# A change to a kernel

A Trainium2 kernel in raw Bass. Each change is traced through the code before it is run; then its result is given, and at the end why.

## The inputs

From the reference program:

~~~python
kernel_name = 'mk_xattn_ffn_d2_seqx_r8_a045a7'
~~~

The reference program's inputs, by name, type and shape:

~~~text
x: float32 [4, 256, 512]
ctx_4096: float32 [4, 1601, 512]
L0_xattn_Wq: float32 [512, 4096]
L0_xattn_Wk: float32 [512, 512]
L0_xattn_Wv: float32 [512, 512]
L0_xattn_Wo: float32 [4096, 512]
L0_ffn_gate_w: float32 [513, 3]
L0_ffn_gate_b: float32 [3]
L0_ffn_w1: float32 [3, 512, 512]
L0_ffn_b1: float32 [3, 512]
L0_ffn_w2: float32 [3, 512, 512]
L0_ffn_b2: float32 [3, 512]
L1_xattn_Wq_w: float32 [512, 512]
L1_xattn_Wq_b: float32 [512]
L1_xattn_Wk_w: float32 [512, 512]
L1_xattn_Wk_b: float32 [512]
L1_xattn_fn_w: float32 [512]
L1_xattn_qn_w: float32 [512]
L1_xattn_kn_w: float32 [512]
L1_ffn_gate_w: float32 [16, 512]
L1_ffn_w_gate_up: float32 [16, 256, 512]
L1_ffn_w_down: float32 [16, 512, 128]
L1_ffn_shared_w_gate_up: float32 [1024, 512]
L1_ffn_shared_w_down: float32 [512, 512]
~~~

## The kernel

This version passes the check below. Parts that the changes do not touch are left out, as marked.

~~~python
import math
from contextlib import ExitStack
import concourse.bass as bass
from concourse import mybir
F32 = mybir.dt.float32
F32R = mybir.dt.float32r
ALU = mybir.AluOpType
ACT = mybir.ActivationFunctionType
AX = mybir.AxisListType
P = 128
def new_semaphore(nc, held, name):
    held.append(nc.alloc_semaphore(name=name))
    return held[-1]
PRIMED = 1
def prime(nc, semaphores):
    for semaphore in semaphores:
        nc.gpsimd.sem_inc(semaphore, PRIMED)
# ... lines 18 to 21 left out
def tile_statistics(dve, stats, x_tile, tile, done):
    dve.bn_stats(stats[:, bass.ds(tile, 1), :].rearrange("p a s -> p (a s)"), x_tile).then_inc(done, 1)
# ... lines 24 to 27 left out
        sem = lambda n: new_semaphore(nc, held, f"{name}_{n}")
# ... lines 29 to 49 left out
                pool.wait_ge(zeroed, 1)
                pool.affine_select(out=ident[:, :], in_=ident[:, :], compare_op=ALU.not_equal, fill=1.0,
                                   base=0, pattern=[[-1, P]], channel_multiplier=1).then_inc(constants_ready, 1)
        if prefetch is not None:
            block.sync(prefetch)
        @block.vector
        def _(dve):
            if x_loaded:
                for t in range(tiles):
                    dve.wait_ge(x_loaded[t], 16)
                    dve.bn_stats(stats[:, t, :], x_res[:, t, :]).then_inc(stats_done, 1)
            for t in range(tiles):
                if x_loaded:
                    dve.wait_ge(stats_done, t + 1)
                dve.bn_aggr(mean_var[:, t, :], stats[:, t, :]).then_inc(mean_done, 1)
            dve.wait_ge(mean_done, tiles)
            dve.tensor_scalar(var_eps[:, :], mean_var[:, :, 1], eps, None, ALU.add).then_inc(var_done, 1)
            dve.wait_ge(deviation_done, 1)
            dve.reciprocal(inverse[:, :], deviation[:, :]).then_inc(inverse_done, 1)
            dve.wait_ge(inverse_done, 1)
            dve.scalar_tensor_tensor(shift[:, :], mean_var[:, :, 0], -1.0, inverse[:, :], ALU.mult, ALU.mult).then_inc(shift_done, 1)
            for t in range(0, tiles, 2):
                dve.tensor_scalar(xn[:, t, :], x_res[:, t, :], mean_var[:, t, 0:1], inverse[:, t:t + 1],
                                  ALU.subtract, ALU.mult).then_inc(normed, 1)
        @block.scalar
        def _(act):
            act.wait_ge(var_done, 1)
            act.activation(deviation[:, :], var_eps[:, :], ACT.Sqrt).then_inc(deviation_done, 1)
            act.wait_ge(shift_done, 1)
            for t in range(1, tiles, 2):
                act.activation(xn[:, t, :], x_res[:, t, :], ACT.Identity, scale=inverse[:, t:t + 1],
                               bias=shift[:, t:t + 1]).then_inc(normed, 1)
def grouped_attention_block(nc, held, x, ctx_in, wq, wk, wv, wo, x_res, xn, stats, ident, ones):
    B, CTX, D = ctx_in.shape
    TOK = x_res.shape[1] * P // B
    QT = TOK // P
    DC = D // P
    HD = P
    KVH = wk.shape[1] // HD
    HPG = wq.shape[1] // HD // KVH
    HEADS = KVH * HPG
    KEYS = TOK + CTX
    WIDTH = KEYS + KEYS % 2
    KT = -(-KEYS // P)
    LAST = KEYS - (KT - 1) * P
    BANK = 512
    CHUNKS = [(c, min(BANK, WIDTH - c)) for c in range(0, WIDTH, BANK)]
    HALVES = [(0, 2 * BANK), (2 * BANK, KEYS)]
    LAT = TOK // P
    STAGES = 4
    SCALE = 1.0 / math.sqrt(HD)
    SQ = 32
    RUNS = P // SQ
    RUN = 480
    BLOCKS = RUN // SQ
    RUN_KEYS = [min(RUN, KEYS - RUN * c) for c in range(RUNS)]
    block_rows = lambda k: max(SQ * c + min(SQ, n - SQ * k) for c, n in enumerate(RUN_KEYS) if n > SQ * k)
    PAIRS = -(-BLOCKS // 2)
    pair_blocks = lambda p: min(2, BLOCKS - 2 * p)
    VG = -(-BLOCKS // 4)
    VPIECES = [(4 * q, 4, P) for q in range(VG - 1)] + [(k, 1, block_rows(k)) for k in range(4 * (VG - 1), BLOCKS)]
    VP = len(VPIECES)
    PT_RING, HL_RING = 4, 4
    SLOTS, TURNS, PROBS = PT_RING, 16, 4
    rows_of = lambda k: LAST if k == KT - 1 else P
    assert QT == 2 and len(CHUNKS) == 4 and HPG == 8 and RUN_KEYS == [480, 480, 480, 417] and PAIRS == 8
    assert [block_rows(k) for k in range(BLOCKS)] == [P] * 13 + [97, 96] and HL_RING == PT_RING
    with ExitStack() as ctx:
        sb = lambda n, s, d=F32: ctx.enter_context(nc.sbuf_tensor(f"a_{n}", s, d))
        sem = lambda n: new_semaphore(nc, held, f"a_{n}")
        TILES = x_res.shape[1]
        mean_var, var_eps = sb("mean_var", [P, TILES, 2]), sb("var_eps", [P, TILES])
        deviation, inverse = sb("deviation", [P, TILES]), sb("inverse", [P, TILES])
        stages = sb("stage", [P, STAGES, D])
        stage = [stages[:, i, :] for i in range(STAGES)]
        v_t = stages[:, :, :].rearrange("p s d -> p (s d)")[:, 0:BLOCKS * HD].rearrange("p (k d) -> p k d", k=BLOCKS)
        hid_hi, hid_lo = sb("hid_hi", [P, DC, WIDTH], F32R), sb("hid_lo", [P, DC, WIDTH], F32R)
        k_hi, k_lo = sb("k_hi", [P, WIDTH], F32R), sb("k_lo", [P, WIDTH], F32R)
        v_hi, v_lo = sb("v_hi", [P, BLOCKS, HD], F32R), sb("v_lo", [P, BLOCKS, HD], F32R)
        probs = [sb(f"probs{j}", [P, KEYS]) for j in range(QT)]
# ... lines 130 to 135 stand in the diff
        wkv_raw = sb("wkv_raw", [P, DC, HD])
        wkv_hi, wkv_lo = sb("wkv_hi", [P, DC, HD], F32R), sb("wkv_lo", [P, DC, HD], F32R)
        wq_raw, wo_raw = sb("wq_raw", [P, DC, HD]), sb("wo_raw", [P, D])
        wq_hi, wq_lo = sb("wq_hi", [P, DC, HD], F32R), sb("wq_lo", [P, DC, HD], F32R)
        wo_hi, wo_lo = sb("wo_hi", [P, D], F32R), sb("wo_lo", [P, D], F32R)
        inv_wide, o_scaled = sb("inv_wide", [P, TOK]), sb("o_scaled", [P, TOK])
        o_hi, o_lo = sb("o_hi", [P, TOK], F32R), sb("o_lo", [P, TOK], F32R)
        half_max, neg_max = sb("half_max", [P, 2]), sb("neg_max", [P, QT])
        half_sum, row_sum, row_inv = sb("half_sum", [P, 2, QT, 2]), sb("row_sum", [P, QT]), sb("row_inv", [P, QT])
        ps_s = ctx.enter_context(nc.psum_tensor("a_ps_s", [P, 4, BANK], F32))
        ps_y = ctx.enter_context(nc.psum_tensor("a_ps_y", [P, QT, BANK], F32))
        ps_o = ctx.enter_context(nc.psum_tensor("a_ps_o", [P, BANK], F32))
        ps_q = ctx.enter_context(nc.psum_tensor("a_ps_q", [P, BANK], F32))
        s_flat = ps_s[:, :, :].rearrange("p c n -> p (c n)")
        value_bank = [ps_q[:, :], ps_q[:, :], ps_q[:, :], ps_y[:, 0, :]]
        turn_bank = [ps_y[:, 1, :], ps_q[:, :], ps_y[:, 0, :], ps_y[:, 1, :]]
        zeroed, constants_ready, edge_zeroed, pad_zeroed = sem("zeroed"), sem("constants_ready"), sem("edge_zeroed"), sem("pad_zeroed")
        x_loaded = [sem(f"x_loaded{t}") for t in range(TILES)]
        x_stats, mean_done, var_done = sem("x_stats"), sem("mean_done"), sem("var_done")
        deviation_done, inverse_done = sem("deviation_done"), sem("inverse_done")
        stage_loaded = [sem(f"stage_loaded{i}") for i in range(STAGES)]
        latents_done, hid_ps, hid_hi_done, hid_done = sem("latents_done"), sem("hid_ps"), sem("hid_hi_done"), sem("hid_done")
        wkv_loaded, wkv_hi_done, wkv_ready = sem("wkv_loaded"), sem("wkv_hi_done"), sem("wkv_ready")
        wq_loaded, wq_hi_done, wq_ready = sem("wq_loaded"), sem("wq_hi_done"), sem("wq_ready")
        wo_loaded, wo_hi_done, wo_ready = sem("wo_loaded"), sem("wo_hi_done"), sem("wo_ready")
        kv_ps, k_hi_done, k_done, vt_done = sem("kv_ps"), sem("k_hi_done"), sem("k_done"), sem("vt_done")
        v_ps, v_hi_done, v_done = sem("v_ps"), sem("v_hi_done"), sem("v_done")
        q_ps, q_hi_done, q_done = sem("q_ps"), sem("q_hi_done"), sem("q_done")
# ... lines 164 to 181 stand in the diff
        x_rows = x.rearrange("b (t p) d -> (b t) p d", p=P)
        flat = lambda w: w[:, :, :].rearrange("p c n -> p (c n)")
        @block.sync
        def _(sp):
            def load_x(t):
                sp.dma_start(x_res[:, t, :], x_rows[t]).then_inc(x_loaded[t], 16)
            def load_wkv(G, kind, g):
                sp.wait_ge(wkv_ready, PRIMED + 2 * G + kind)
                sp.dma_start(wkv_raw[:, :, :], wkv_v[kind][:, :, bass.ds(g * HD, HD)]).then_inc(wkv_loaded, 16)
            def load_wq(u, head):
                sp.wait_ge(wq_ready, PRIMED + u)
                sp.dma_start(wq_raw[:, :, :], wq_v[:, :, bass.ds(head * HD, HD)]).then_inc(wq_loaded, 16)
            def load_wo(u, head):
                sp.wait_ge(wo_ready, PRIMED + u)
                sp.dma_start(wo_raw[:, :], wo[bass.ds(head * HD, HD), :]).then_inc(wo_loaded, 16)
            def load_context(i, r, first):
                if r >= STAGES:
                    sp.wait_ge(hid_ps, KT * i + r - STAGES + 1)
                elif not first:
                    sp.wait_ge(v_ps, VG * KVH * i)
# ... lines 202 to 225 stand in the diff
                if not final:
                    load_wkv(G + 1, 0, g_next)
                step(u0 + 1, 1, h0 + 1, wo_of=None)
                step(u0 + 2, 0, h0 + 2)
                if not final:
                    load_wkv(G + 1, 1, g_next)
                step(u0 + 3, 1, h0 + 3)
                step(u0 + 4, 0, h0 + 4)
                step(u0 + 5, 1, h0 + 5)
                if context_of is not None:
                    for r in range(LAT, STAGES):
                        load_context(context_of, r, False)
                step(u0 + 6, 0, h0 + 6, wq_next=not final)
                step(u0 + 7, 1, h0 + 7, wq_next=not final)
                load_wo(u0 + 7, h0 + 7)
            def batch(b, final):
                with sp.Fori(0, KVH - 1) as g:
                    group(b * KVH + g, g, False, None)
                group(b * KVH + KVH - 1, KVH - 1, final, None if final else b + 1)
            load_x(0)
            load_x(1)
            load_context(0, 2, True)
            load_context(0, 3, True)
            load_wkv(0, 0, 0)
            load_wq(0, 0)
            for r in range(STAGES, KT):
                load_context(0, r, True)
            load_wkv(0, 1, 0)
            load_wq(1, 1)
            for t in range(QT, TILES):
                load_x(t)
            with sp.Fori(0, B - 1) as b:
                batch(b, False)
                for r in range(STAGES, KT):
                    load_context(b + 1, r, False)
            batch(B - 1, True)
        @block.gpsimd
        def _(pool):
            pool.memset(ident[:, :], 0.0).then_inc(zeroed, 1)
            pool.memset(ones[:, :], 1.0).then_inc(constants_ready, 1)
            pool.wait_ge(zeroed, 1)
            pool.affine_select(out=ident[:, :], in_=ident[:, :], compare_op=ALU.not_equal, fill=1.0,
                               base=0, pattern=[[-1, P]], channel_multiplier=1).then_inc(constants_ready, 1)
            pool.memset(hid_hi[:, :, KEYS:WIDTH].bitcast(F32), 0.0).then_inc(pad_zeroed, 1)
            pool.memset(hid_lo[:, :, KEYS:WIDTH].bitcast(F32), 0.0).then_inc(pad_zeroed, 1)
            def low(out, raw, hi, hi_done, n, ready):
                pool.wait_ge(hi_done, n)
                pool.tensor_tensor(out, raw, hi.bitcast(F32), ALU.subtract).then_inc(ready, 1)
            def wkv_low(m):
                low(flat(wkv_lo), flat(wkv_raw), flat(wkv_hi), wkv_hi_done, m + 1, wkv_ready)
            def wq_low(u):
                low(flat(wq_lo), flat(wq_raw), flat(wq_hi), wq_hi_done, u + 1, wq_ready)
            def wo_low(u):
                low(wo_lo[:, :], wo_raw[:, :], wo_hi[:, :], wo_hi_done, u + 1, wo_ready)
            def probs_low(u, lo, hi):
                for p in range(lo, hi):
                    m, slot = pair_blocks(p), p % HL_RING
                    low(pt_lo[:, slot, 0:m, :], turned[:, slot, 0:m, :], pt_hi[:, slot, 0:m, :],
                        pt_hi_done, PAIRS * u + p + 1, pt_done)
            def step(u, wq_next=True):
                probs_low(u - 2, 4, PAIRS)
                if wq_next:
                    wq_low(u + 1)
                wo_low(u - 2)
                probs_low(u - 1, 0, 4)
            def second_step(G, final):
                u = G * HPG + 1
                if not final:
                    wkv_low(2 * G + 2)
                wq_low(u + 1)
                probs_low(u - 1, 0, 4)
            def group(G, final):
                second_step(G, final)
                with pool.Fori(0, HPG - 3) as i:
                    step(G * HPG + i + 2)
                step(G * HPG + HPG - 1, wq_next=not final)
            def drain(l, first=True, values_of=None, wq_next=None):
                if first:
                    probs_low(l - 1, 4, PAIRS)
                    wo_low(l - 1)
# ... lines 306 to 331 left out
        def _(pe):
# ... lines 333 to 346 left out
            def scores(u, j, half):
                if j == 0 and half == 0:
                    pe.wait_ge(q_done, u + 1)
                pe.wait_ge(probs_done, PROBS + 4 * u + 2 * j + half - 1)
                for c in (2 * half, 2 * half + 1):
# ... lines 352 to 355 left out
            def weigh_values(u, lo, hi):
                for p in range(lo, hi):
# ... lines 358 to 403 left out
            def values(G, c, wide=None):
# ... lines 405 to 416 left out
                project(value_bank[c][:, 0:n], wkv_hi, wkv_lo, RUN * c, n).then_inc(kv_ps, 1)
# ... lines 418 to 524 left out
                keys(G, 3, of_batch=b)
                queries(n, wide=n if tail else None)
                if tail:
                    output(l, last=True)
                pe.wait_ge(k_done, 4 * (G + 1))
                scores(n, 0, 0)
                scores(n, 0, 1)
                values(G, 0)
                scores(n, 1, 0)
                values(G, 1)
                scores(n, 1, 1)
                pe.wait_ge(vt_done, 4 * G + 2)
                queries(n + 1)
                values(G, 2)
            def finish(l):
                w = l - 1
                spread_inverses(w)
                weigh_values(w, 3, PAIRS)
                output(w)
                weigh_values(l, 0, PAIRS)
                spread_inverses(l)
                output(l, last=True)
            def batch(b):
                with pe.Fori(0, KVH - 1) as g:
                    group(b * KVH + g, False)
                    to_next_group(b * KVH + g + 1)
                group(b * KVH + KVH - 1, True)
            pe.wait_ge(constants_ready, 2)
            transpose_inputs(0, range(KT), True)
            pe.wait_ge(pad_zeroed, 2)
            first_group(0, False)
            with pe.Fori(0, B - 1) as b:
                batch(b)
                to_next_batch(b + 1)
                first_group(b + 1, True)
            batch(B - 1)
            finish(B * HEADS - 1)
        @block.scalar
        def _(act):
            def deviations(lo, hi, n):
                act.wait_ge(var_done, n)
                act.activation(deviation[:, lo:hi], var_eps[:, lo:hi], ACT.Sqrt).then_inc(deviation_done, 1)
            def inputs_high(i, rows):
                for r in rows:
                    n = rows_of(r)
                    act.wait_ge(hid_ps, KT * i + r + 1)
                    act.activation(hid_hi[:, :, r * P:r * P + n],
                                   ps_s[:, r % 4, :].rearrange("p (c n) -> p c n", c=DC)[:, :, 0:n],
                                   ACT.Copy).then_inc(hid_hi_done, 1)
            def wkv_high(m, uses):
                act.wait_ge(wkv_loaded, 16 * (m + 1))
                act.wait_ge(kv_ps, PRIMED + uses)
                act.activation(flat(wkv_hi), flat(wkv_raw), ACT.Copy).then_inc(wkv_hi_done, 1)
            def wq_high(u):
                act.wait_ge(wq_loaded, 16 * (u + 1))
                act.wait_ge(q_ps, PRIMED + u)
                act.activation(flat(wq_hi), flat(wq_raw), ACT.Copy).then_inc(wq_hi_done, 1)
            def wo_high(u):
                act.wait_ge(wo_loaded, 16 * (u + 1))
                act.wait_ge(y_ps, PRIMED + u)
                act.activation(wo_hi[:, :], wo_raw[:, :], ACT.Copy).then_inc(wo_hi_done, 1)
            def keys_high(G, c):
                c0, n = CHUNKS[c]
                act.wait_ge(kv_ps, PRIMED + 8 * G + c + 1)
                act.activation(k_hi[:, c0:c0 + n], ps_s[:, c, 0:n], ACT.Copy).then_inc(k_hi_done, 1)
            def values_out(G, c):
                act.wait_ge(kv_ps, PRIMED + 8 * G + 4 + c + 1)
                whole, rest = RUN_KEYS[c] // SQ, RUN_KEYS[c] % SQ
                if rest:
                    act.activation(v_t[:, whole, SQ * c:SQ * c + rest], value_bank[c][:, SQ * whole:SQ * whole + rest], ACT.Copy)
                act.activation(v_t[:, 0:whole, SQ * c:SQ * (c + 1)],
                               value_bank[c][:, 0:SQ * whole].rearrange("p (k r) -> p k r", k=whole), ACT.Copy).then_inc(vt_done, 1)
            def values_high(G):
                for i, (k, m, n) in enumerate(VPIECES):
                    act.wait_ge(v_ps, VG * G + min(i, VG - 1) + 1)
                    act.activation(v_hi[0:n, k:k + m, :],
                                   turn_bank[k // 4][0:n, (k % 4) * P:(k % 4 + m) * P].rearrange("p (k d) -> p k d", k=m),
                                   ACT.Copy).then_inc(v_hi_done, 1)
            def queries_high(u):
                act.wait_ge(q_ps, PRIMED + u + 1)
# ... lines 605 to 612 stand in the diff
            def probs_high(u, lo, hi):
                for p in range(lo, hi):
                    m, slot = pair_blocks(p), p % HL_RING
                    act.wait_ge(turn_done, TURNS + PAIRS * u + p + 1)
                    act.wait_ge(pv_ps, SLOTS + PAIRS * u + p + 1 - HL_RING)
                    act.activation(pt_hi[:, slot, 0:m, :], turned[:, slot, 0:m, :], ACT.Copy).then_inc(pt_hi_done, 1)
            def widen_inverses(u):
                act.wait_ge(inv_ps, PRIMED + u + 1)
                act.wait_ge(scale_done, PRIMED + u)
                act.activation(inv_wide[:, :], ps_q[:, TOK:2 * TOK], ACT.Copy).then_inc(wide_done, 1)
            def output_high(u):
                act.wait_ge(scale_done, PRIMED + u + 1)
                act.wait_ge(y_ps, PRIMED + u)
                act.activation(o_hi[:, :], o_scaled[:, :], ACT.Copy).then_inc(o_hi_done, 1)
            def step(u, a, wq_next=True, ahead=True):
                v, w = u - 1, u - 2
                wo_high(w)
                probs_high(w, 5, 6)
                if wq_next:
                    wq_high(u + 1)
                widen_inverses(w)
                probs_high(w, 6, PAIRS)
                exponentials(u, a, 0, 0)
                exponentials(u, a, 0, 1)
                probs_high(v, 0, 3)
                output_high(w)
                exponentials(u, a, 1, 0)
                probs_high(v, 3, 4)
                if ahead:
                    queries_high(u + 1)
                probs_high(v, 4, 5)
                exponentials(u, a, 1, 1)
            def second_step(G, final):
                n = G * HPG
                wq_high(n + 2)
                exponentials(n + 1, 1, 0, 0)
                values_out(G, 3)
                exponentials(n + 1, 1, 0, 1)
                if not final:
                    wkv_high(2 * G + 2, 8 * G + 8)
                values_high(G)
                probs_high(n, 0, 3)
                exponentials(n + 1, 1, 1, 0)
                probs_high(n, 3, 4)
                queries_high(n + 2)
                probs_high(n, 4, 5)
                exponentials(n + 1, 1, 1, 1)
            def group(G, of_batch_end, final):
                u0 = G * HPG
                second_step(G, final)
                with act.Fori(0, (HPG - 4) // 2) as i:
                    step(u0 + 2 * i + 2, 0)
                    step(u0 + 2 * i + 3, 1)
                step(u0 + 6, 0)
                step(u0 + 7, 1, wq_next=not final, ahead=not of_batch_end)
            def to_next_group(G):
                n = G * HPG
                l, w = n - 1, n - 2
                wo_high(w)
                probs_high(w, 5, 7)
                keys_high(G, 0)
                widen_inverses(w)
                wq_high(n + 1)
                probs_high(w, 7, PAIRS)
                keys_high(G, 1)
                probs_high(l, 0, 2)
                keys_high(G, 2)
                probs_high(l, 2, 4)
                output_high(w)
                keys_high(G, 3)
                wkv_high(2 * G + 1, 8 * G + 4)
                probs_high(l, 4, 5)
                wo_high(l)
                probs_high(l, 5, 6)
                exponentials(n, 0, 0, 0)
                probs_high(l, 6, 7)
                exponentials(n, 0, 0, 1)
                values_out(G, 0)
                widen_inverses(l)
                probs_high(l, 7, PAIRS)
# ... lines 693 to 768 left out
            wq_high(0)
            inputs_high(0, range(KT))
            deviations(QT, TILES, 2)
            first_group(0, False)
            with act.Fori(0, B - 1) as b:
                batch(b, False)
                to_next_batch(b + 1)
                first_group(b + 1, True)
            batch(B - 1, True)
            finish(B * HEADS - 1)
        @block.vector
        def _(dve):
            def moments(lo, hi, n):
                for t in range(lo, hi):
                    dve.wait_ge(x_loaded[t], 16)
                    dve.bn_stats(stats[:, t, :], x_res[:, t, :]).then_inc(x_stats, 1)
                for t in range(lo, hi):
                    dve.wait_ge(x_stats, t + 1)
                    dve.bn_aggr(mean_var[:, t, :], stats[:, t, :]).then_inc(mean_done, 1)
                dve.wait_ge(mean_done, hi)
                dve.tensor_scalar(var_eps[:, lo:hi], mean_var[:, lo:hi, 1], 1e-5, None, ALU.add).then_inc(var_done, 1)
                dve.wait_ge(deviation_done, n)
                dve.reciprocal(inverse[:, lo:hi], deviation[:, lo:hi]).then_inc(inverse_done, 1)
                dve.wait_ge(inverse_done, n)
            def latents(i, first):
                if not first:
                    dve.wait_ge(v_ps, VG * KVH * i)
                for r in range(LAT):
                    tile = QT * i + r
                    if first:
                        mean, scale = mean_var[:, tile, 0:1], inverse[:, tile:tile + 1]
                    else:
                        mean = mean_var[:, bass.ds(tile, 1), 0:1].rearrange("p a s -> p (a s)")
                        scale = inverse[:, bass.ds(tile, 1)]
                    dve.tensor_scalar(stage[r], x_res[:, bass.ds(tile, 1), :].rearrange("p a d -> p (a d)"), mean, scale,
                                      ALU.subtract, ALU.mult).then_inc(latents_done, 1)
            def inputs_low(i, rows):
                for r in rows:
                    n = rows_of(r)
                    dve.wait_ge(hid_hi_done, KT * i + r + 1)
                    dve.tensor_tensor(hid_lo[:, :, r * P:r * P + n],
                                      ps_s[:, r % 4, :].rearrange("p (c n) -> p c n", c=DC)[:, :, 0:n],
                                      hid_hi[:, :, r * P:r * P + n].bitcast(F32), ALU.subtract).then_inc(hid_done, 1)
            def keys_low(G, c):
                c0, n = CHUNKS[c]
                dve.wait_ge(k_hi_done, 4 * G + c + 1)
                dve.tensor_tensor(k_lo[:, c0:c0 + n], ps_s[:, c, 0:n], k_hi[:, c0:c0 + n].bitcast(F32),
                                  ALU.subtract).then_inc(k_done, 1)
            def values_low(G, lo, hi):
                for i in range(lo, hi):
                    k, m, n = VPIECES[i]
                    dve.wait_ge(v_hi_done, VP * G + (i + 1 if i < VG - 1 else VP))
                    dve.tensor_tensor(v_lo[0:n, k:k + m, :],
                                      turn_bank[k // 4][0:n, (k % 4) * P:(k % 4 + m) * P].rearrange("p (k d) -> p k d", k=m),
                                      v_hi[0:n, k:k + m, :].bitcast(F32), ALU.subtract).then_inc(v_done, 1)
            def queries_low(u):
                dve.wait_ge(q_hi_done, u + 1)
                dve.tensor_tensor(q_lo[:, :], ps_q[:, 0:TOK], q_hi[:, :].bitcast(F32), ALU.subtract).then_inc(q_done, 1)
            def maximum(u, j, half):
                lo, hi = HALVES[half]
                dve.wait_ge(s_ps, 4 * u + 2 * j + half + 1)
                dve.reduce_max(half_max[:, half:half + 1], s_flat[:, lo:hi], AX.X).then_inc(max_done, 1)
            def negate_maximum(u, j):
                dve.wait_ge(max_done, 4 * u + 2 * j + 2)
                dve.wait_ge(probs_done, PROBS + 4 * u + 2 * j - 2)
                dve.tensor_scalar(neg_max[:, j:j + 1], half_max[:, 0:1], half_max[:, 1:2], -SCALE, ALU.max,
                                  ALU.mult).then_inc(neg_max_done, 1)
            def maxima(u, j):
                maximum(u, j, 0)
                maximum(u, j, 1)
                negate_maximum(u, j)
            def sums(u, a):
                dve.wait_ge(probs_done, PROBS + 4 * (u + 1))
                dve.tensor_tensor(row_sum[:, :], half_sum[:, a, :, 0], half_sum[:, a, :, 1], ALU.add).then_inc(sum_done, 1)
            def inverse_sums(u):
                dve.wait_ge(sum_done, u + 1)
                dve.wait_ge(inv_ps, PRIMED + u)
                dve.reciprocal(row_inv[:, :], row_sum[:, :]).then_inc(inv_done, 1)
            def turn(u, a, lo, hi):
                for p in range(lo, hi):
# ... lines 849 to 855 stand in the diff
                                  ).then_inc(turn_done, 1)
            def scale(u):
                dve.wait_ge(pv_ps, SLOTS + PAIRS * (u + 1))
                dve.wait_ge(wide_done, PRIMED + u + 1)
                dve.tensor_tensor(o_scaled[:, :], ps_o[:, 0:TOK], inv_wide[:, :], ALU.mult).then_inc(scale_done, 1)
            def output_low(u):
                dve.wait_ge(o_hi_done, u + 1)
                dve.tensor_tensor(o_lo[:, :], o_scaled[:, :], o_hi[:, :].bitcast(F32), ALU.subtract).then_inc(o_done, 1)
            def add_output(G, b):
                dve.wait_ge(y_ps, PRIMED + HPG * (G + 1))
                for j in range(QT):
                    x_tile = x_res[:, bass.ds(QT * b + j, 1), :].rearrange("p a d -> p (a d)")
                    dve.wait_ge(y_added, PRIMED + QT * G + j)
                    dve.tensor_tensor(x_tile, ps_y[:, j, :], x_tile, ALU.add).then_inc(y_added, 1)
            def step(u, a, ahead=True):
                v, w = u - 1, u - 2
                turn(w, a, 7, PAIRS)
                maximum(u, 0, 0)
                sums(v, 1 - a)
                maximum(u, 0, 1)
                negate_maximum(u, 0)
                turn(v, 1 - a, 0, 2)
                inverse_sums(v)
                scale(w)
                turn(v, 1 - a, 2, 3)
                maximum(u, 1, 0)
                maximum(u, 1, 1)
                negate_maximum(u, 1)
                output_low(w)
                turn(v, 1 - a, 3, 5)
                if ahead:
                    queries_low(u + 1)
                turn(v, 1 - a, 5, 7)
            def second_step(G):
                n = G * HPG
                maximum(n + 1, 0, 0)
                sums(n, 0)
                maximum(n + 1, 0, 1)
                negate_maximum(n + 1, 0)
                turn(n, 0, 0, 2)
                inverse_sums(n)
                values_low(G, 0, 2)
                turn(n, 0, 2, 3)
                values_low(G, 2, VP)
                maxima(n + 1, 1)
                turn(n, 0, 3, 5)
                queries_low(n + 2)
                turn(n, 0, 5, 7)
            def group(G, of_batch_end):
                u0 = G * HPG
                second_step(G)
                with dve.Fori(0, (HPG - 4) // 2) as i:
                    step(u0 + 2 * i + 2, 0)
                    step(u0 + 2 * i + 3, 1)
                step(u0 + 6, 0)
                step(u0 + 7, 1, ahead=not of_batch_end)
            def to_next_group(G, b):
                n = G * HPG
                l, w = n - 1, n - 2
                turn(w, 0, 7, PAIRS)
                keys_low(G, 0)
                turn(l, 1, 0, 1)
                sums(l, 1)
                inverse_sums(l)
                keys_low(G, 1)
                turn(l, 1, 1, 3)
                keys_low(G, 2)
                scale(w)
                turn(l, 1, 3, 4)
                output_low(w)
                keys_low(G, 3)
                turn(l, 1, 4, 6)
                maximum(n, 0, 0)
                turn(l, 1, 6, 7)
                maximum(n, 0, 1)
                negate_maximum(n, 0)
                turn(l, 1, 7, PAIRS)
                maxima(n, 1)
                scale(l)
                queries_low(n + 1)
# ... lines 936 to 1011 left out
            for a in range(2):
                for j in range(QT):
                    dve.memset(traded[a][P - SQ:P, j, :, RUN_KEYS[-1]:RUN], 0.0).then_inc(edge_zeroed, 1)
# ... lines 1015 to 1028 left out
        self.engine, self.semaphore, self.count = engine, semaphore, 0
# ... lines 1030 to 1054 left out
def gated_experts_block(nc, held, gate_w, gate_b, w1, b1, w2, b2, x_res, xn, stats, ident, ones, batches):
    TILES, D = x_res.shape[1], x_res.shape[2]
    E, _, F = w1.shape
# ... lines 1058 to 1068 left out
    with ExitStack() as ctx:
        sb = lambda n, s, d=F32: ctx.enter_context(nc.sbuf_tensor(f"b_{n}", s, d))
        sem = lambda n: new_semaphore(nc, held, f"b_{n}")
# ... lines 1072 to 1204 left out
        def _(act):
            def split_hi(e, i):
                raw, hi, _ = weight_piece(e, i)
# ... lines 1208 to 1213 left out
                act.activation(hi, raw, ACT.Copy).then_inc(w_hi_done, 1)
# ... lines 1215 to 1251 left out
        def _(dve):
            chain = Chain(dve, router)
            def split_lo(e, i):
                raw, hi, lo = weight_piece(e, i)
                dve.wait_ge(w_hi_done, PIECES * e + i + 1)
                dve.tensor_tensor(lo, raw, hi.bitcast(F32), ALU.subtract).then_inc(w_done, 1)
# ... lines 1258 to 1328 left out
def normed_attention_block(nc, held, ctx_in, wq, bq, wk, bk, fn_w, qn_w, kn_w, x_res, xn, stats, ident, ones):
    B, CTX, D = ctx_in.shape
    TILES = x_res.shape[1]
    QT = TILES // B
    TOK = QT * P
# ... lines 1334 to 1336 left out
    WIDTH = CTX + CTX % 2
    BANK = 512
    CHUNKS = [(c, min(BANK, WIDTH - c)) for c in range(0, WIDTH, BANK)]
    HALVES = [(0, 2 * BANK), (2 * BANK, CTX)]
# ... lines 1341 to 1352 left out
    with ExitStack() as ctx:
        sb = lambda n, s, d=F32: ctx.enter_context(nc.sbuf_tensor(f"c_{n}", s, d))
        sem = lambda n: new_semaphore(nc, held, f"c_{n}")
# ... lines 1356 to 1363 left out
        probs = [shared[:, j * WIDTH:(j + 1) * WIDTH] for j in range(QT)]
# ... lines 1365 to 1447 left out
        def _(pe):
# ... lines 1449 to 1504 left out
            with pe.Fori(0, B) as b:
# ... lines 1506 to 1539 left out
                def scores(j):
                    for half in range(2):
                        if j:
                            pe.wait_ge(s_scaled, PRIMED + 2 * QT * b + half + 1)
                        for ch in (2 * half, 2 * half + 1):
# ... lines 1545 to 1554 left out
                        if j == 1 and half == 0:
                            transpose_probs(0, 0)
                            transpose_probs(0, 1)
                def transpose_probs(j, g):
# ... lines 1559 to 1565 left out
                    for k in range(GROUP * g, min(GROUP * (g + 1), KT)):
                        r = rows_of(k)
                        tr = pe.transpose(ps_t[0:r, n % 2, (k % GROUP) * P:(k % GROUP + 1) * P], probs[j][:, k * P:k * P + r], ident[:, :])
# ... lines 1569 to 1591 left out
        def _(act):
# ... lines 1593 to 1636 left out
            with act.Fori(0, B) as b:
# ... lines 1638 to 1689 left out
                for j in range(QT):
                    act.wait_ge(neg_max_done, QT * b + j + 1)
                    for half, (lo, hi) in enumerate(HALVES):
                        act.activation(probs[j][:, lo:hi], probs[j][:, lo:hi], ACT.Exp, bias=neg_max[:, j:j + 1], scale=SCALE,
                                       accum_out=half_sum[:, j, half:half + 1]).then_inc(probs_done, 1)
# ... lines 1695 to 1703 left out
        def _(dve):
# ... lines 1705 to 1748 left out
            with dve.Fori(0, B) as b:
# ... lines 1750 to 1756 left out
                def output(b, j):
                    x_tile = x_res[:, bass.ds(QT * b + j, 1), :].rearrange("p a d -> p (a d)")
                    dve.wait_ge(o_ps, PRIMED + QT * b + j + 1)
                    dve.scalar_tensor_tensor(probs[j][:, 0:D], ps_p[:, j, :], row_inv[:, j:j + 1], fn_row[:, :], ALU.mult,
                                             ALU.mult).then_inc(o_scaled, 1)
                    dve.wait_ge(o_scaled, PRIMED + QT * b + j + 1)
                    dve.tensor_tensor(x_tile, probs[j][:, 0:D], x_tile, ALU.add).then_inc(added, 1)
# ... lines 1764 to 1804 left out
                for j in range(QT):
                    for half, (lo, hi) in enumerate(HALVES):
                        if j == 1 and half == 1:
                            probs_lo(0, 0)
                            probs_lo(0, 1)
                        dve.wait_ge(s_ps, PRIMED + 2 * QT * b + 2 * j + half + 1)
                        dve.scalar_tensor_tensor(probs[j][:, lo:hi], s_flat[:, lo:hi], q_inv_now[:, j:j + 1], key_inv[:, lo:hi],
                                                 ALU.mult, ALU.mult).then_inc(s_scaled, 1)
                        dve.wait_ge(s_scaled, PRIMED + 2 * QT * b + 2 * j + half + 1)
                        dve.reduce_max(half_max[:, half:half + 1], probs[j][:, lo:hi], AX.X).then_inc(max_done, 1)
# ... lines 1815 to 1833 left out
def routed_experts_block(nc, held, gate_w, w_gate_up, w_down, shared_gate_up, shared_down, x_res, xn, ident, ones, out):
    TILES, D = x_res.shape[1], x_res.shape[2]
    E, I2, _ = w_gate_up.shape
    I = I2 // 2
# ... lines 1838 to 1845 left out
    with ExitStack() as ctx:
        sb = lambda n, s, d=F32: ctx.enter_context(nc.sbuf_tensor(f"d_{n}", s, d))
        sem = lambda n: new_semaphore(nc, held, f"d_{n}")
# ... lines 1849 to 1874 left out
        y_ps, added, stored = sem("y_ps"), sem("added"), sem("stored")
# ... lines 1876 to 1879 left out
        def _(sp):
# ... lines 1881 to 1899 left out
            for t in range(TILES):
                sp.wait_ge(added, TILES * (N - 1) + t + 1)
                sp.dma_start(tile_rows[t], x_res[:, t, :]).then_inc(stored, 16)
            sp.wait_ge(stored, 16 * TILES)
# ... lines 1904 to 1909 left out
        def _(pe):
# ... lines 1911 to 1924 left out
            def up(n, last, a, tc, quarter):
                k, half = quarter // 2, quarter % 2
# ... lines 1927 to 1930 left out
                for c in range(half * DC // 2, (half + 1) * DC // 2):
# ... lines 1932 to 2147 left out
def kernel(**inputs):
# ... lines 2149 to 2153 left out
    for name in _INS:
        a = _np.ascontiguousarray(inputs[name])
        arrays[f"in_{name}"] = a
        args.append(nc.dram_tensor(f"in_{name}", a.shape, mybir.dt.from_np(a.dtype), kind="ExternalInput").ap())
    out = nc.dram_tensor("out_x", inputs["x"].shape, F32, kind="ExternalOutput").ap()
    layers(nc, *args, out)
    return _run(nc, [arrays], core_ids=[0]).results[0]["out_x"]
~~~

## The check

Each version is built for the chip and then run in the instruction-level simulator with its race detector on. The run must end, and the outputs must be finite and agree with the reference within bounds. A version can fail by a data race, a semaphore race, a deadlock, NaN or inf, wrong values, a read of memory that it has not written, or a refusal by the build. The simulator fills memory that was never written with NaN and refuses most reads of bytes that still belong to an earlier tile. The race detector takes semaphore waits and drains, with what follows from them, as order. Queue order serves between TensorE's matmuls and transposes, except in the row-tile case below; on another engine it does not order a compute instruction's write after an earlier compute instruction's read, whatever the distance. It also counts as data races, when nothing orders them, two engines on one PSUM bank and 32-partition quadrant, reads included; two matmuls from different row tiles of one tiling mode into one bank and quadrant; and two Pool instructions in which different Q7 cores both read or both write the same 16 partitions, the cores being counted from each operand's start partition. A wait on an engine's compute instruction covers its earlier compute instructions. Most reads of SBUF or PSUM bytes last written under another tensor's name are refused, padding included.

## Change 1, to the kernel above

~~~diff
--- before.py
+++ after.py
@@ -130,6 +130,7 @@
         traded_odd = sb("traded", [P, QT, RUNS, RUN])
         traded_even = xn[:, :, :].rearrange("p t d -> p (t d)")[:, 0:QT * RUNS * RUN].rearrange("p (j g r) -> p j g r", j=QT, g=RUNS)
         traded = [traded_even, traded_odd[:, :, :, :]]
+        rows_out = [[nc.dram_tensor(f"a_rows{a}{j}", [P, KEYS], F32).ap() for j in range(QT)] for a in range(2)]
         turned = sb("turned", [P, PT_RING, 2, TOK])
         pt_hi, pt_lo = sb("pt_hi", [P, HL_RING, 2, TOK], F32R), sb("pt_lo", [P, HL_RING, 2, TOK], F32R)
         q_hi, q_lo = sb("q_hi", [P, TOK], F32R), sb("q_lo", [P, TOK], F32R)
@@ -164,18 +165,21 @@
         s_ps, max_done, neg_max_done, probs_done = sem("s_ps"), sem("max_done"), sem("neg_max_done"), sem("probs_done")
         sum_done, inv_done, inv_ps = sem("sum_done"), sem("inv_done"), sem("inv_ps")
         wide_done = sem("wide_done")
+        stored = [[sem(f"stored{j}{half}") for half in range(2)] for j in range(QT)]
         trade_done = [sem(f"trade_done{j}") for j in range(QT)]
         turn_done, pt_hi_done, pt_done, pv_ps = sem("turn_done"), sem("pt_hi_done"), sem("pt_done"), sem("pv_ps")
         scale_done, o_hi_done, o_done = sem("scale_done"), sem("o_hi_done"), sem("o_done")
         y_ps, y_added, stats_done = sem("y_ps"), sem("y_added"), sem("stats_done")
-        TRADE = 16 * RUNS * RUNS
+        TRADE, STORED = 16 * RUNS, 16
         prime(nc, (wq_ready, wo_ready, wkv_ready, q_ps, kv_ps, inv_ps, wide_done, scale_done, y_ps, y_added))
         for ring in (pt_done, pv_ps):
             nc.gpsimd.sem_inc(ring, SLOTS)
         nc.gpsimd.sem_inc(turn_done, TURNS)
         nc.gpsimd.sem_inc(probs_done, PROBS)
         for done in trade_done:
-            nc.gpsimd.sem_inc(done, TRADE)
+            nc.gpsimd.sem_inc(done, 2 * TRADE)
+        for done in stored[0] + stored[1]:
+            nc.gpsimd.sem_inc(done, STORED)
         block = ctx.enter_context(nc.Block())
         wkv_v = [w.rearrange("(c p) n -> p c n", p=P) for w in (wk, wv)]
         wq_v = wq.rearrange("(c p) n -> p c n", p=P)
@@ -202,24 +206,34 @@
                 n = rows_of(r)
                 sp.dma_start(stage[r % STAGES][0:n, :], ctx_in[i, (r - LAT) * P:(r - LAT) * P + n, :]
                              ).then_inc(stage_loaded[r % STAGES], 16)
-            def trade(u, a, j, half):
+            def store(u, a, j, half):
+                lo, hi = (RUN * 2 * half, RUN * 2) if half == 0 else (RUN * 2, KEYS)
                 sp.wait_ge(probs_done, PROBS + 4 * u + 2 * j + half + 1)
+                if half == 0:
+                    sp.wait_ge(trade_done[j], TRADE + TRADE * u)
+                sp.dma_start(rows_out[a][j][:, lo:hi], probs[j][:, lo:hi]).then_inc(stored[j][half], 16)
+            def fetch(u, a, j, half):
+                sp.wait_ge(stored[j][half], STORED + STORED * (u + 1))
                 if j == 0 and half == 0:
                     sp.wait_ge(turn_done, PAIRS * u + TURNS - PAIRS)
                 for c in (2 * half, 2 * half + 1):
                     n = RUN_KEYS[c]
-                    for g in range(RUNS):
-                        sp.dma_start(traded[a][SQ * c:SQ * (c + 1), j, g, 0:n], probs[j][SQ * g:SQ * (g + 1), RUN * c:RUN * c + n]
-                                     ).then_inc(trade_done[j], 16)
+                    sp.dma_start(traded[a][SQ * c:SQ * (c + 1), j, :, 0:n],
+                                 rows_out[a][j][:, RUN * c:RUN * c + n].rearrange("(g r) n -> r g n", g=RUNS)
+                                 ).then_inc(trade_done[j], 16)
             def step(u, a, head, wq_next=True, wo_of=1):
-                trade(u, a, 0, 0)
-                trade(u, a, 0, 1)
+                store(u, a, 0, 0)
+                store(u, a, 0, 1)
+                fetch(u, a, 0, 0)
+                fetch(u, a, 0, 1)
                 if wq_next:
                     load_wq(u + 2, (head + 2) % HEADS)
                 if wo_of is not None:
                     load_wo(u - wo_of, head - wo_of)
-                trade(u, a, 1, 0)
-                trade(u, a, 1, 1)
+                store(u, a, 1, 0)
+                store(u, a, 1, 1)
+                fetch(u, a, 1, 0)
+                fetch(u, a, 1, 1)
             def group(G, g, final, context_of):
                 u0, h0, g_next = G * HPG, g * HPG, (g + 1) % KVH
                 step(u0, 0, h0, wo_of=0)
@@ -605,8 +619,9 @@
                 act.activation(q_hi[:, :], ps_q[:, 0:TOK], ACT.Copy).then_inc(q_hi_done, 1)
             def exponentials(u, a, j, half):
                 act.wait_ge(neg_max_done, QT * u + j + 1)
+                act.wait_ge(stored[j][0], STORED + STORED * u)
                 if half == 0:
-                    act.wait_ge(trade_done[j], TRADE + TRADE * u)
+                    act.wait_ge(stored[j][1], STORED + STORED * u)
                 lo, hi = HALVES[half]
                 act.activation(probs[j][:, lo:hi], s_flat[:, lo:hi], ACT.Exp, bias=neg_max[:, j:j + 1], scale=SCALE,
                                accum_out=half_sum[:, a, j, half:half + 1]).then_inc(probs_done, 1)
@@ -849,7 +864,7 @@
                     m, slot = pair_blocks(p), p % PT_RING
                     if p == 0:
                         for j in range(QT):
-                            dve.wait_ge(trade_done[j], TRADE + TRADE * (u + 1))
+                            dve.wait_ge(trade_done[j], 2 * TRADE + TRADE * (u + 1))
                     dve.wait_ge(pt_done, SLOTS + PAIRS * u + p + 1 - PT_RING)
                     dve.transpose(turned[:, slot, 0:m, :].rearrange("p k (q r) -> p k q r", r=SQ),
                                   traded[a][:, :, :, 2 * SQ * p:2 * SQ * p + SQ * m].rearrange("p j g (k r) -> p k (j g) r", k=m)
~~~

### Trace

1. Hunks in order.
- Allocation: adds four DRAM tensors `rows_out[a][j]`, each `[P, KEYS]` F32.
- Semaphores: adds `stored[j][half]`. `TRADE` goes from 256 to 64, with `STORED` = 16. `trade_done[j]` is primed with 128 and `stored` with 16.
- SP: `trade` becomes `store` (probs to DRAM) and `fetch` (DRAM to `traded[a]`). `step` is reordered to two stores, then two fetches, per `j`.
- ACT: in `exponentials` the `trade_done[j]` wait is replaced by `stored` waits.
- DVE: the wait in `turn` becomes `2 * TRADE + TRADE * (u + 1)`.

2. Sizes. `RUN_KEYS` is 480, 480, 480, 417, so KEYS = 1857. `store` half 0 takes columns 0:960 and half 1 takes 960:1857. `fetch` half 0 takes c = 0, 1, which is 0:960. Half 1 takes c = 2, 3, which is 960:1440 and 1440:1857. Each fetch half therefore reads exactly what the store of that half wrote, with nothing unwritten.

3. Shapes. The fetch destination is `traded[a][32c:32c+32, j, :, 0:n]`, which is [32, 4, n]. The source `"(g r) n -> r g n"` with g = 4 is [32, 4, n]. Source row 32g + r lands on partition 32c + r, slot g. The removed code sent `probs[j][SQ*g + r]` to `traded[SQ*c + r, j, g]`, which is the same mapping. Only the DRAM side is permuted. The SBUF side takes its partitions from dim 0, and the last dim is contiguous. Values are right when the order holds.

4. Is the source of a store finished? `exponentials` half 0 writes 0:1024 and half 1 writes 1024:1857. `store` half 0 waits `probs_done >= 4 + 4u + 2j + 1`, which covers 0:960. Half 1 waits for one more increment and covers 960:1857. This closes.

5. May ACT overwrite `probs[j]` while a store reads it? Half 0 of `exponentials(u)` waits `stored[j][0]` and `stored[j][1]`, both for 16 + 16u, meaning all stores through u-1. At u = 0 this is the priming of 16, and at u = 1 it is 32, after one store. The next store of that pair needs the new exponential, so only one store is in flight per `stored` semaphore. No mixing of increments is possible there.

6. Does `fetch` read DRAM after the store has landed? It waits `stored[j][half] >= 16 + 16(u+1)`, the full 16 of store u. At u = 0 that is 32, at u = 7 it is 144. The Trainium skill's DMA page says the full increment means the data has landed. Sound.

7. May `fetch(u)` overwrite `traded[a]` while DVE still reads u-2? `fetch(u, a, 0, 0)` waits `turn_done >= 8u + 8`. Turns of unit t bring it to 16 + 8(t+1), so this means unit u-2 is complete. At u = 0 and u = 1 the values 8 and 16 are met by the priming of 16. The later fetches of the step follow that wait on SP, so this reuse is ordered.

8. Now the counts on `trade_done[j]`. One unit issues 2 halves × 2 values of c = 4 DMAs, so 64. The priming is 128. After units 0 through t are all complete it holds 128 + 64(t+1). The DVE wait in `turn(u, ..., p == 0)` asks for 128 + 64(u+1): 192 for unit 0, 256 for unit 1. The total is right, with no deadlock. The store's wait 64 + 64u equals completion of unit u-2: at u = 1 it is 128, met by the priming, and at u = 2 it is 192.

9. Question: can fetches of unit u already be adding to `trade_done[0]` while those of unit u-1 are still in flight? The removed wait in `exponentials(u, a, j, 0)` asked for `TRADE + TRADE * u` over a priming of `TRADE`, meaning every trade through u-1. That held back unit u's exponentials, and so its trades, until unit u-1's had landed. It is gone, so another chain is needed.

10. Search for that chain with j = 0, units 0 and 1. SP issues `fetch(0, 0, 0, ·)` and goes on through `store(0, 0, 1, ·)`, `fetch(0, 0, 1, ·)`, `store(1, 1, 0, ·)` and `fetch(1, 1, 0, ·)`. The waits of `store(1, 1, 0, ·)` and `fetch(1, 1, 0, ·)` are:
- `trade_done[0] >= 128`, met by the priming;
- `probs_done` for `exponentials(1, 1, 0, 0)` and `(0, 1)`;
- `stored[0][·]` for unit 1;
- `turn_done >= 16`, met by the priming.

None needs `fetch(0, 0, 0, ·)` to have landed.

11. Could the exponentials of unit 1 imply it? They wait `neg_max_done`, which comes from DVE. In `second_step` DVE runs `maximum(n + 1, 0, 0)`, `sums(n, 0)`, `maximum(n + 1, 0, 1)`, `negate_maximum(n + 1, 0)`, and only then `turn(n, 0, 0, 2)`, whose p = 0 holds the `trade_done` waits. ACT runs `exponentials(n + 1, 1, 0, ·)` before `probs_high(n, 0, 3)`. Some PE lines are left out. A PE wait before `scores(1, 0, ·)` on anything produced after `turn(0)` would block DVE's `maximum(1, 0, ·)`, which precedes that turn. Thus the unseen lines cannot supply the order without deadlock. Pool sees unit 0's data only through `pt_hi_done`, after the turn. The `load_wq` and `load_wo` waits in SP's unit 0 step reach no further.

12. A middle trip is the same: in `step(u)`, `negate_maximum(u, 0)` precedes `turn(v, 1 - a, 0, 2)`. The `turn_done` wait in `fetch(u)` covers only u-2. For j = 1 the order exists, since `maximum(u, 1, 0)` follows the turn's waits on DVE. `to_next_group` also has it, with `turn(l, 1, 0, 1)` before `maximum(n, 0, 0)`.

13. Consequence for j = 0. DVE waits `trade_done[0] >= 192` while eight DMAs, four from each unit, may be adding to it. Three unit 0 fetches plus one from unit 1 also make 128 + 64. The DMA page of the Trainium skill warns of exactly this: two DMAs in flight on one semaphore let the later one fill the earlier one's count, and completion is not FIFO per issuing engine. Issue order on SP does not repair it. The wait can be met by different increments. If it is met early, `dve.transpose` reads `traded[0]` still being written, a data race behind it.

14. Remaining places. The store's wait at u = 2 counts on the same semaphore, though unit 0 is otherwise ordered only through the racy DVE wait. The zeroed edge in columns 417:480 is outside the fetch with n = 417. SBUF does not grow. Four semaphores are added, and the total cannot be formed from the printed lines.

15. Weighing. Mapping, bytes and totals hold. The fault is the lost ordering between consecutive units' fetches on `trade_done[0]`, present from the first `turn(0)` on. The semaphore ambiguity comes before the data race it would cause. A semaphore race is expected. The remaining doubt is whether the detector flags increments that arrive in order in the simulated run.

Verdict before the run: it fails with a semaphore race (chance of passing: 17 in 100).

### Result

The version passed the check. It also gave the right result on a Trainium2 chip.

## Why change 1 passed

A near version failed with a semaphore race:

~~~text
SemaphoreRace: SP (I-16612) waits for semaphore $152 a_stored0 >= 48, which can be met by SP (I-136) (incremented it to 48) and also by SP (I-140) (incremented it to 64): on hardware the wait may pass after either.
~~~

From that version to this one:

~~~diff
--- before.py
+++ after.py
@@ -166,10 +166,10 @@
         sum_done, inv_done, inv_ps = sem("sum_done"), sem("inv_done"), sem("inv_ps")
         wide_done = sem("wide_done")
-        stored = [sem(f"stored{j}") for j in range(QT)]
+        stored = [[sem(f"stored{j}{half}") for half in range(2)] for j in range(QT)]
         trade_done = [sem(f"trade_done{j}") for j in range(QT)]
         turn_done, pt_hi_done, pt_done, pv_ps = sem("turn_done"), sem("pt_hi_done"), sem("pt_done"), sem("pv_ps")
         scale_done, o_hi_done, o_done = sem("scale_done"), sem("o_hi_done"), sem("o_done")
         y_ps, y_added, stats_done = sem("y_ps"), sem("y_added"), sem("stats_done")
-        TRADE, STORED = 16 * RUNS, 32
+        TRADE, STORED = 16 * RUNS, 16
         prime(nc, (wq_ready, wo_ready, wkv_ready, q_ps, kv_ps, inv_ps, wide_done, scale_done, y_ps, y_added))
         for ring in (pt_done, pv_ps):
@@ -179,5 +179,5 @@
         for done in trade_done:
             nc.gpsimd.sem_inc(done, 2 * TRADE)
-        for done in stored:
+        for done in stored[0] + stored[1]:
             nc.gpsimd.sem_inc(done, STORED)
         block = ctx.enter_context(nc.Block())
@@ -212,7 +212,7 @@
                 if half == 0:
                     sp.wait_ge(trade_done[j], TRADE + TRADE * u)
-                sp.dma_start(rows_out[a][j][:, lo:hi], probs[j][:, lo:hi]).then_inc(stored[j], 16)
+                sp.dma_start(rows_out[a][j][:, lo:hi], probs[j][:, lo:hi]).then_inc(stored[j][half], 16)
             def fetch(u, a, j, half):
-                sp.wait_ge(stored[j], STORED + STORED * u + 16 * (half + 1))
+                sp.wait_ge(stored[j][half], STORED + STORED * (u + 1))
                 if j == 0 and half == 0:
                     sp.wait_ge(turn_done, PAIRS * u + TURNS - PAIRS)
@@ -620,6 +620,7 @@
             def exponentials(u, a, j, half):
                 act.wait_ge(neg_max_done, QT * u + j + 1)
+                act.wait_ge(stored[j][0], STORED + STORED * u)
                 if half == 0:
-                    act.wait_ge(stored[j], STORED + STORED * u)
+                    act.wait_ge(stored[j][1], STORED + STORED * u)
                 lo, hi = HALVES[half]
                 act.activation(probs[j][:, lo:hi], s_flat[:, lo:hi], ACT.Exp, bias=neg_max[:, j:j + 1], scale=SCALE,
~~~

The riskiest place was counting two stores per `j` while both are in flight. The near version kept one `stored[j]`, primed with 32. Its first fetch waited for 32 + 16 = 48, though both halves had been issued. The message says I-136 (to 48) or I-140 (to 64) can meet it; these are likely the stores of halves 0 and 1. Now `.then_inc(stored[j][half], 16)` gives each half its own semaphore. ACT waits for both halves of unit u-1 before new probabilities, so each `stored` semaphore has one store in flight.

`trade_done[0]` is shared by consecutive units, but their fetches do not mix. `fetch(1, 1, 0, 0)` follows `sp.wait_ge(stored[j][half], STORED + STORED * (u + 1))`, 48, met by unit 1's store, which SP issued after unit 0's `j` = 0 fetches. The check's rule that a wait on an engine's compute instruction covers its earlier ones does not speak of DMAs; that the detector lets this store's completion cover the earlier fetches of its queue is likely. The DMA page supports it on the chip: an increment lands only after every earlier write from that SDMA engine. Slowest dims are 128 for stores and 32 for fetches, so both use k = 16. Thus 192 means unit 0's four fetches.

The trace in hindsight. Step 10 went wrong. It lists "`stored[0][·]` for unit 1" among the waits and concludes "None needs `fetch(0, 0, 0, ·)` to have landed". It assumed that a completed store says nothing about earlier DMAs on the same queue. The SP order in `step`, the DMA page's statement that an increment lands only after every earlier write from that SDMA engine, and the equal k = 16 would have shown the order.

Step 13 cites "completion is not FIFO" too widely: the page's example is a later DMA with k = 1 after one with k = 16. Its mix of three unit 0 fetches and one from unit 1 cannot arise, nor can the data race behind it. Step 9 looked for a replacement chain, and steps 11 and 12 sought it only in compute engines. Step 14 calls the DVE wait racy; in fact the store's own wait of 192 at u = 2 proves unit 0's fetches complete and protects `rows_out` reuse. Steps 5 and 6 correctly closed the near version's fault.

To carry over. When DMAs of consecutive rounds share a semaphore, check whether a completion wait on a later DMA of the same queue stands between the rounds; on the chip, for DMAs issued from SP or ACT, this covers the earlier DMAs only if the later one uses every SDMA engine they used. Give separate semaphores to DMAs issued back to back when a wait needs just one of them.
